# A change to a kernel

A Trainium2 kernel in raw Bass. Each change is traced through the code before it is run; then its result is given, and at the end why.

## The inputs

From the reference program:

~~~python
kernel_name = 'mk_flamingo_gated_d1_seqx_r4_3d3011'
~~~

The reference program's inputs, by name, type and shape:

~~~text
x: float32 [4, 512, 512]
ctx_1024: float32 [4, 512, 256]
g_xattn: float32 [1]
g_ffn: float32 [1]
L0_xattn_in_proj_w: float32 [512, 256]
L0_xattn_conv_w: float32 [512, 4]
L0_xattn_conv_b: float32 [512]
L0_xattn_x_proj_w: float32 [48, 512]
L0_xattn_dt_proj_w: float32 [512, 16]
L0_xattn_dt_proj_b: float32 [512]
L0_xattn_A_log: float32 [512, 16]
L0_xattn_D: float32 [512]
L0_ffn_Wr: float32 [32, 512]
L0_ffn_U: float32 [32, 512, 16]
L0_ffn_V: float32 [32, 16, 512]
L0_ffn_attr: float32 [32, 32]
L0_ffn_Wa: float32 [1, 32]
~~~

## The kernel

This version passes the check below. Parts that the changes do not touch are left out, as marked.

~~~python
from contextlib import ExitStack
import concourse.bass as bass
from concourse import mybir
ALU = mybir.AluOpType
ACT = mybir.ActivationFunctionType
F32 = mybir.dt.float32
I32 = mybir.dt.int32
U32 = mybir.dt.uint32
P = 128
Q = 4
EPS = 1e-5
GATE_EPS = 1e-8
RING = 12
DECAYS = 3
BANKS = 3
U_RING = 6
POOL_SETS = [[2, 5], [2, 4, 6], [2, 4, 6], [1, 3, 5, 7]]
def flamingo(nc, x, ctx_t, g_xattn, g_ffn, in_w_t, conv_w, conv_b, x_w_t, dt_w_t, dt_b, a_log, d_skip,
             router_t, u_w, v_w, attr_t, attr_w, out):
    B, L, E = x.shape
    DM = ctx_t.shape[1]
    KD = DM // P
    DR = dt_w_t.shape[0]
    NS = a_log.shape[1]
    S = router_t.shape[1]
    R = u_w.shape[1] // S
    AD = attr_t.shape[0]
    TAPS = conv_w.shape[1]
    BROW = 32
    PAIRS = NS // 2
    TILES = B * Q
    BLOCKS = B * Q
    H = L // 2
    PHASE = [(b, k, 0, L) for b in range(B - 1) for k in range(Q)]
    PHASE += [(B - 1, k, c0, H) for c0 in (0, H) for k in range(Q)]
    F = len(PHASE)
    LAST = F - 1
    SPLIT = Q * (B - 1)
    EARLY = TILES - 2
    assert L == E == Q * P and S * R == Q * P and TAPS == 4 and NS == 16
    def rows_ready(T):
        return Q * (T // Q + 1) if T < EARLY else F
    def pool_pairs(b):
        return POOL_SETS[b]
    def pe_pairs(b):
        return [p for p in range(PAIRS) if p not in POOL_SETS[b]]
    def by_act(b, p):
        return b > 0 and p == pe_pairs(b)[-1]
    def on_pool(f, n):
        return n // 2 in POOL_SETS[PHASE[f][0]]
    def on_dve(f, n):
        return f == 0 and n < 2
    PE_TILES = [(f, n) for f in range(F) for n in range(NS) if not on_pool(f, n) and not on_dve(f, n)]
    POOL_TILES = [(f, p) for f in range(F) for p in pool_pairs(PHASE[f][0])]
    DIAGONALS = [(0, p) for p in pe_pairs(0)[1:] + [0]]
    DIAGONALS += [(b, p) for b in range(1, B) for p in pe_pairs(b) if not by_act(b, p)]
    by_pe = {tile: i for i, tile in enumerate(PE_TILES)}
    by_pool = {tile: i for i, tile in enumerate(POOL_TILES)}
    PE_LAST = dict(PE_TILES)
    def position(tile):
        return NS * tile[0] + tile[1]
    def first_phase(b):
        return PHASE.index((b, 0, 0, L if b + 1 < B else H))
    STATS = {}
    for T in range(EARLY):
        STATS.setdefault(rows_ready(T) + (0, 0, 1, 2)[T % Q] if rows_ready(T) < F else rows_ready(T), []).append(T)
    TURN = {}
    def pass_through(kind, i):
        TURN[kind, i] = len(TURN)
    pass_through("b", 0)
# ... lines 71 to 84 left out
    HELD = {11: [0, 1], 12: [2, 3], 13: [4, 5], 14: [6], 15: [7]}
    with ExitStack() as ctx:
        def sb(name, shape, dt=F32):
            return ctx.enter_context(nc.sbuf_tensor(name, shape, dt))
        def psum(name, shape):
            return ctx.enter_context(nc.psum_tensor(name, shape, F32))
        def sem(name):
            return ctx.enter_context(nc.semaphore(name))
# ... lines 93 to 108 left out
        v_sb = sb("v_sb", [P, Q, E])
# ... lines 110 to 123 left out
        c_bc = sb("c_bc", [P, NS, L])
# ... lines 125 to 128 left out
        state = sb("state", [P, RING, L])
# ... lines 130 to 151 left out
        hug = sb("hug", [P, S * R])
        hug_t = sb("hug_t", [P, Q, P])
        ot = sb("ot", [P, E])
        out_rows = out.rearrange("b l e -> (b l) e")
        at_sb = hug[0:AD, 0:S]
        wa_wide = hug[0:AD, P:2 * P]
        bc_rows = nc.dram_tensor("bc_rows", [B * 2 * NS, L], F32).ap()
        p_s = [psum(f"p_s{i}", [P, L]) for i in range(BANKS)]
        p_y = psum("p_y", [P, Q, P])
        p_v = psum("p_v", [P, E])
        p_f = psum("p_f", [P, E])
        p_pr = psum("p_pr", [P, L])
# ... lines 164 to 174 left out
        s_cbc = [sem(f"c_broadcast{i}") for i in range(PAIRS)]
        s_out = sem("out_stored")
# ... lines 177 to 189 left out
        pe_v = sem("pe_v")
# ... lines 191 to 194 left out
        ac_turn = sem("act_turn_copied")
# ... lines 196 to 199 left out
        ac_pre = sem("act_residual_placed")
        ac_h = sem("act_h")
        ac_e = sem("act_exp_scores")
        ac_out = sem("act_out")
        ve_tap = sem("dve_taps")
        ve_u = sem("dve_u")
        ve_dl = sem("dve_delta")
        ve_zs = sem("dve_z_statistics")
        ve_du = sem("dve_du")
        ve_dbu = sem("dve_dbu")
        ve_scan = sem("dve_scanned")
        ve_sz = sem("dve_silu_z")
        ve_x2 = sem("dve_gated_y_and_residual")
        ve_fs = sem("dve_residual_statistics")
        ve_top = sem("dve_top")
        ve_g = sem("dve_gates")
        ve_hug = sem("dve_gated_hu")
        po_diag = sem("pool_diagonals")
# ... lines 218 to 220 left out
        po_cs = sem("pool_c_times_state")
# ... lines 222 to 224 left out
        def conv_bank(q):
            return bank_open[q] if q < 5 else p_pr
        def conv_v(q):
            return x2[:, q // Q, q % Q, :] if q < 5 else vsp[:, :]
        def close_place(T, which):
            return c_bc[:, Q * which + T % Q, :]
        def h_of(T):
            return h[:, :] if T < EARLY else close_place(T, 0)
        def ht_of(T):
            return h_t[:, :, :] if T < EARLY else close_place(T, 1).rearrange("p (k m) -> p k m", m=P)
        def hug_of(T):
            return hug[:, :] if T < EARLY else close_place(T, 2)
        def hugt_of(T):
            return hug_t[:, :, :] if T < EARLY else close_place(T, 3).rearrange("p (k m) -> p k m", m=P)
        def ot_of(T):
            return ot[:, :] if T < EARLY else state[:, T % Q, :]
        p_y_rows = p_y[:, :, :].rearrange("p t m -> p (t m)")
        v_close = {14: p_v, 15: p_f}
        hu_close = {14: p_pr, 15: p_s[0]}
        sc_close = {14: p_s[1], 15: p_y_rows}
        turn_close = {15: p_s[2]}
        def v_bank(T):
            return v_close.get(T, p_v)
        def hu_bank(T):
            return hu_close.get(T, p_f)
        def sc_bank(T):
            return sc_close.get(T, p_f)
        def turn_bank(kind, i):
            if kind in ("h", "hug") and i in turn_close:
                return turn_close[i][:, :].rearrange("p (t m) -> p t m", m=P)
            return p_tr
        def x2_of(T):
            return x2[:, T // Q % 2, T % Q, :]
        def slot(g):
            return state[:, g % RING, :]
        def diagonals_of(p):
            return pair_b[:, p, :].rearrange("p (n t m) -> p n t m", n=2, m=P)
        def rows_of_b(p):
            return pair_b[:, p, :].rearrange("p (n l) -> p n l", n=2)
        def broadcasts_of_b(b, p):
            return sum(p in pool_pairs(a) for a in range(b + 1)) + (p == 0)
        ZOPS = 6
        FOPS = 3
        GOPS = 9
        def wait_for_du(eng, f):
            if f:
                eng.wait_ge(po_du, f)
            else:
                eng.wait_ge(ve_du, 1)
        block = ctx.enter_context(nc.Block())
        @block.sync
        def _(eng):
            def load_ctx(b):
                eng.dma_start(cx[:, :, :], ctx_t[b].rearrange("(k p) l -> p k l", p=P)).then_inc(s_cx, 16)
            def load_x(b, k):
                eng.dma_start(xs[:, b % 2, k, :], x[b, k * P:(k + 1) * P, :]).then_inc(s_x[b % 2][k], 16)
            def store_bc(b):
                eng.wait_ge(ac_xd, b + 1)
                eng.dma_start(bc_rows[b * 2 * NS:(b + 1) * 2 * NS, :], xd[BROW:BROW + 2 * NS, :]).then_inc(s_cst, 16)
                eng.wait_ge(s_cst, 16 * (b + 1))
            def broadcast(b, row, dest):
                rows = bc_rows[b * 2 * NS + row:b * 2 * NS + row + 2, :].rearrange("a l -> (a l)")
                return eng.dma_start(dest.rearrange("p a l -> p (a l)"), rows.partition_broadcast(P))
            def broadcast_b(b, p):
                if b:
                    before = first_phase(b) - 1
                    if p in pool_pairs(b - 1):
                        eng.wait_ge(po_dbu, by_pool[before, p] + 1)
                    else:
                        eng.wait_ge(pe_dbu, by_pe[before, 2 * p + 1] + 1)
                broadcast(b, 2 * p, rows_of_b(p)).then_inc(s_bbc[p], 16)
            def broadcast_c(b, p):
                if b:
                    eng.wait_ge(po_cs, PAIRS * (Q * b - 1) + p + 1)
                broadcast(b, NS + 2 * p, c_bc[:, 2 * p:2 * p + 2, :]).then_inc(s_cbc[p], 16)
            def store_out(T):
                eng.wait_ge(ac_out, T + 1)
                eng.dma_start(out_rows[T * P:(T + 1) * P, :], ot_of(T)).then_inc(s_out, 16)
            by_rows = in_w_t.rearrange("(k p) e -> p k e", p=P)
            eng.dma_start(w_in[:, :, 0:P], by_rows[:, :, 0:P]).then_inc(s_first, 16)
            load_ctx(0)
            eng.dma_start(w_in[:, :, P:], by_rows[:, :, P:]).then_inc(s_rest, 16)
            eng.dma_start(cw[:, :, :], conv_w.rearrange("(c p) k -> p c k", p=P)).then_inc(s_conv, 16)
            with nc.allow_non_contiguous_dma(reason="one number for each channel"):
# ... lines 309 to 361 left out
                        load_x(b + 1, j)
                if turning:
                    for p in range(4, PAIRS):
                        broadcast_c(b + 1, p)
            for T in range(EARLY, TILES):
                store_out(T)
            eng.wait_ge(s_out, 16 * TILES)
        @block.gpsimd
        def _(eng):
            eng.memset(w_small[:, :, DR:BROW], 0.0).then_inc(po_k, 1)
            eng.memset(ident[:, :], 0.0).then_inc(po_k, 1)
            eng.memset(one_row[:, :], 0.0).then_inc(po_k, 1)
            eng.memset(eps_c[:, :], EPS).then_inc(po_k, 1)
# ... lines 375 to 382 left out
            def diagonals(b, i):
# ... lines 384 to 388 left out
                if i == 0 or b == 0:
                    eng.wait_ge(ac_turn, TURN["b", b] + 1)
                if b:
                    before = first_phase(b) - 1
# ... lines 393 to 401 left out
            def times_u(f):
                b, k, c0, w = PHASE[f]
                eng.wait_ge(ve_dl, f + 1)
                eng.wait_ge(pe_turn, TURN["du", f - 1] + 1)
                eng.wait_ge(po_dbu, by_pool[f, pool_pairs(b)[0]])
                if f == 1:
                    eng.wait_ge(ve_dbu, 2)
                eng.tensor_tensor(du[:, 0:w], delta[:, f % 2, 0:w], u[:, (Q * b + k) % U_RING, c0:c0 + w],
                                  ALU.mult).then_inc(po_du, 1)
            def times_b(f, p):
                b, k, c0, w = PHASE[f]
# ... lines 413 to 415 left out
                if i >= 2:
                    before, q = POOL_TILES[i - 2]
                    eng.wait_ge(ve_scan, NS * before + 2 * q + 2)
                elif i == 1:
                    eng.wait_ge(ve_scan, 2)
                if p == pool_pairs(b)[0]:
                    wait_for_du(eng, f)
                eng.tensor_tensor(dbu[:, i % 2, :, 0:w], du[:, 0:w].unsqueeze(1).to_broadcast([P, 2, w]),
                                  rows_of_b(p)[:, :, c0:c0 + w], ALU.mult).then_inc(po_dbu, 1)
            def times_c(f, p):
                b, k, c0, w = PHASE[f]
                g = NS * f + 2 * p
                eng.wait_ge(ve_scan, g + 2)
                if k == 0:
                    eng.wait_ge(s_cbc[p], 16 * (b + 1))
                pair = state[:, g % RING:g % RING + 2, 0:w]
                if c0 + w < L:
                    eng.tensor_copy(carry[:, k, 2 * p:2 * p + 2], pair[:, :, w - 1]).then_inc(po_carry, 1)
                    eng.wait_ge(po_carry, PAIRS * (f - SPLIT) + p + 1)
                eng.tensor_tensor(pair, pair, c_bc[:, 2 * p:2 * p + 2, c0:c0 + w], ALU.mult).then_inc(po_cs, 1)
            def scale_of_z(b):
                eng.wait_ge(ve_zs, 2 * Q * (b + 1))
# ... lines 438 to 442 left out
                eng.wait_ge(po_zs, ZOPS * b + 2)
                eng.tensor_tensor(zr[:, b % 2, 0, :], zv[:, 1, :], half[:, :], ALU.mult).then_inc(po_zs, 1)
                eng.tensor_tensor(zv[:, 0, :], zv[:, 1, :], minus_half[:, :], ALU.mult).then_inc(po_zs, 1)
                eng.wait_ge(po_zs, ZOPS * b + 4)
                eng.tensor_tensor(zr[:, b % 2, 1, :], zmv[:, :, 0], zv[:, 0, :], ALU.mult).then_inc(po_zs, 1)
                eng.wait_ge(po_zs, ZOPS * b + 5)
                eng.wait_ge(ac_k, 2)
                eng.tensor_scalar(zr[:, b % 2, 2:4, :], zr[:, b % 2, 0:2, :], gx[:, :], None, ALU.mult).then_inc(po_zs, 1)
            def scale_of_f(T):
                i = T % Q
                eng.wait_ge(ve_fs, FOPS * T + 3)
                if T >= Q:
                    eng.wait_ge(ac_h, T - Q + 1)
                eng.tensor_tensor(fr[:, i, 0:1], fmv[:, i, 1:2], minus_half[:, 0:1], ALU.pow).then_inc(po_fs, 1)
                eng.wait_ge(po_fs, 2 * T + 1)
                eng.tensor_scalar(fr[:, i, 1:2], fmv[:, i, 0:1], fr[:, i, 0:1], -1.0, ALU.mult, ALU.mult).then_inc(po_fs, 1)
# ... lines 459 to 520 left out
        def _(eng):
            def in_projection(q):
                b, e = q // Q, q % Q
                eng.wait_ge(s_cx, 16 * (b + 1))
                if q == 1:
                    eng.wait_ge(s_rest, 16)
                if q >= 5:
                    eng.wait_ge(ve_dl, q - 3)
                for k in range(KD):
                    mm = eng.matmul(conv_bank(q)[:, :], w_in[:, k, e * P:(e + 1) * P], cx[:, k, :],
                                    start=(k == 0), stop=(k == KD - 1))
                mm.then_inc(pe_in, 1)
            def small_projection(b, blocks):
                for k in blocks:
                    eng.wait_ge(ve_u, Q * b + Q if b else k + 1)
                    mm = eng.matmul(p_pr[0:BROW + 2 * NS, :], w_small[:, k, :], u[:, (Q * b + k) % U_RING, :],
                                    start=(k == 0), stop=(k == Q - 1))
                if Q - 1 in blocks:
                    mm.then_inc(pe_xd, 1)
            def dt_projection(f):
                b, e, c0, w = PHASE[f]
                eng.wait_ge(ac_xd, b + 1)
                if f:
                    eng.wait_ge(ve_dl, f)
                if f > 1:
                    eng.wait_ge(ve_u, min(f + Q, BLOCKS))
                eng.matmul(p_pr[:, 0:w], w_dt[:, e * P:(e + 1) * P], xd[0:DR + 1, c0:c0 + w],
                           start=True, stop=True).then_inc(pe_dt, 1)
            def bank_free(kind, i):
                if kind in ("h", "hug") and i in turn_close:
                    if kind == "hug":
                        eng.wait_ge(ac_turn, TURN["h", i] + 1)
                    else:
                        eng.wait_ge(ve_scan, NS * F)
                elif kind == "hug" and i == EARLY:
                    eng.wait_ge(ac_turn, TURN["h", i] + 1)
                elif TURN[kind, i]:
                    eng.wait_ge(ac_turn, TURN[kind, i])
            def turn_b(b):
                eng.wait_ge(ac_xd, b + 1)
                bank_free("b", b)
                for t in range(Q):
                    mm = eng.transpose(p_tr[:, t, 0:NS], xd[BROW:BROW + NS, t * P:(t + 1) * P],
                                       ident[BROW:BROW + NS, BROW:BROW + NS])
                mm.then_inc(pe_turn, 1)
            def turn(kind, i, source, blocks=Q):
                bank_free(kind, i)
                for k in range(blocks):
                    mm = eng.transpose(turn_bank(kind, i)[:, k, :], source[:, k * P:(k + 1) * P], ident[:, :])
                mm.then_inc(pe_turn, 1)
            def turn_du(f):
                wait_for_du(eng, f)
                turn("du", f, du[:, :], PHASE[f][3] // P)
            def turn_sz(f):
                eng.wait_ge(ve_sz, f + 1)
                turn("sz", f, zh[:, :], PHASE[f][3] // P)
            def turn_h(T):
                eng.wait_ge(ac_h, T + 1)
                turn("h", T, h_of(T))
            def turn_gated(T):
                eng.wait_ge(ve_hug, T + 1)
                turn("hug", T, hug_of(T))
            def make_dbu(f, n):
# ... lines 584 to 594 left out
                if g >= BANKS:
                    eng.wait_ge(ve_scan, g - BANKS + 1)
                for t in range(w // P):
                    mm = eng.matmul(p_s[g % BANKS][:, t * P:(t + 1) * P], du_t[:, f % 2, t, :], diagonals_of(n // 2)[:, n % 2, c0 // P + t, :],
                                    start=(t == 0), stop=(t == w // P - 1))
                mm.then_inc(pe_dbu, 1)
            def skip(f):
                eng.wait_ge(ac_skip, f + 1)
                if f:
                    eng.wait_ge(ve_x2, 2 * f)
                else:
                    eng.wait_ge(ac_k, 4)
                for t in range(PHASE[f][3] // P):
                    mm = eng.matmul(p_y[:, t, :], skipped[:, t * P:(t + 1) * P], ident[:, :], is_transpose=True,
                                    start=(t == 0), stop=False)
                mm.then_inc(pe_skip, 1)
            def add_y(f, n):
                eng.wait_ge(po_cs, PAIRS * f + n // 2 + 1)
                blocks = PHASE[f][3] // P
                for t in range(blocks):
                    mm = eng.matmul(p_y[:, t, :], slot(NS * f + n)[:, t * P:(t + 1) * P], ident[:, :], is_transpose=True,
                                    start=False, stop=(n == NS - 1 and t == blocks - 1))
                mm.then_inc(pe_y, 1)
            def scores(T):
                eng.wait_ge(ac_turn, TURN["h", T] + 1)
                if T and T < EARLY:
                    eng.wait_ge(ve_hug, T)
                if T == EARLY:
                    eng.wait_ge(ve_scan, NS * F)
                if T > EARLY:
                    eng.wait_ge(ve_x2, 2 * F)
                for k in range(Q):
                    mm = eng.matmul(sc_bank(T)[:, 0:S], ht_of(T)[:, k, :], router[:, k, :], start=(k == 0), stop=(k == Q - 1))
                mm.then_inc(pe_sc, 1)
            def times_u_weights(T, blocks):
                if 0 in blocks:
                    if T < EARLY:
                        eng.wait_ge(ve_g, GOPS * (T + 1))
                    else:
                        eng.wait_ge(ve_hug, EARLY)
                for k in blocks:
                    mm = eng.matmul(hu_bank(T)[:, :], ht_of(T)[:, k, :], u_sb[:, k, :], start=(k == 0), stop=(k == Q - 1))
                if Q - 1 in blocks:
                    mm.then_inc(pe_hu, 1)
            def times_v(T, blocks):
                if 0 in blocks:
                    eng.wait_ge(ac_pre, T + 1)
                    eng.wait_ge(ac_turn, TURN["hug", T] + 1)
                for k in blocks:
                    mm = eng.matmul(v_bank(T)[:, :], hugt_of(T)[:, k, :], v_sb[:, k, :], start=False, stop=(k == Q - 1),
                                    skip_group_check=True)
                if Q - 1 in blocks:
                    mm.then_inc(pe_v, 1)
            eng.wait_ge(s_first, 16)
            for q in range(Q):
                in_projection(q)
            eng.wait_ge(s_second, 16 * 6)
            eng.wait_ge(po_k, 9)
            small_projection(0, range(Q))
            dt_projection(0)
# ... lines 655 to 657 left out
            for f in range(F):
# ... lines 659 to 664 left out
                for n in range(NS):
# ... lines 666 to 673 left out
                    if n == 1:
                        if f == 0:
                            eng.wait_ge(s_w, 16 * 5)
                            eng.wait_ge(ve_k, 3)
                            eng.matmul(p_y_rows[:, 0:S], wa_wide, at_sb, start=True, stop=True).then_inc(pe_k, 1)
                        if turning:
                            small_projection(b + 1, range(0, 2))
# ... lines 681 to 688 left out
                            scores(mid)
                    if n == 3 and tail >= 0:
                        turn_gated(tail)
                    if n == 4 and f < LAST:
                        dt_projection(f + 1)
                    if n == 5 and tail >= 0:
                        times_v(tail, [0, 1])
                    if n == 6:
                        if turning:
                            turn_b(b + 1)
                        if tail >= 0:
                            times_v(tail, [2])
                    if n == 7 and tail >= 0:
                        times_v(tail, [3])
                    if n == 8 and mid >= 0:
                        times_u_weights(mid, [0, 1])
                    if n == 9 and f + 5 < BLOCKS:
                        in_projection(f + 5)
                    if n == 10 and mid >= 0:
# ... lines 708 to 712 left out
                    if n == 15 and Q <= f < EARLY + Q and f % Q:
                        turn_h(f - Q)
            add_y(LAST, 8)
            turn_sz(LAST)
            for n in range(9, NS):
                add_y(LAST, n)
            turn_h(14)
            scores(14)
            turn_h(15)
            scores(15)
            times_u_weights(14, range(Q))
            times_u_weights(15, range(Q))
            turn_gated(14)
            times_v(14, range(Q))
            turn_gated(15)
            times_v(15, range(Q))
        @block.scalar
        def _(eng):
            def conv_first(q):
                eng.wait_ge(pe_in, q + 1)
                if q >= 5:
                    eng.wait_ge(ve_dl, q - 3)
                eng.activation(conv_v(q), conv_bank(q)[:, :], ACT.Identity, bias=cb[:, q % Q:q % Q + 1],
                               scale=cw[:, q % Q, TAPS - 1:TAPS]).then_inc(ac_cv, 1)
            def tanh_v(q):
                eng.wait_ge(ve_tap, 3 * q + 3)
                eng.activation(conv_bank(q)[:, :], conv_v(q), ACT.Tanh).then_inc(ac_th, 1)
            def copy_small(b):
                eng.wait_ge(pe_xd, b + 1)
                if b:
                    eng.wait_ge(pe_dt, Q * b)
                    eng.wait_ge(s_cst, 16 * b)
                    eng.wait_ge(pe_turn, TURN["b", b - 1] + 1)
                eng.activation(xd[:, :], p_pr[0:BROW + 2 * NS, :], ACT.Identity, bias=one_row[:, :]).then_inc(ac_xd, 1)
            def softplus(f, part):
                w = PHASE[f][3]
                sp = vsp[:, 0:w]
# ... lines 750 to 762 left out
            def copy_turn(kind, i, dest):
                eng.wait_ge(pe_turn, TURN[kind, i] + 1)
                blocks = PHASE[i][3] // P if kind in ("du", "sz") else Q
                bank = turn_bank(kind, i)
                eng.activation(dest, bank[:, :, 0:NS] if kind == "b" else bank[:, 0:blocks, :], ACT.Copy).then_inc(ac_turn, 1)
            def copy_b(b):
                if b:
                    if b > 1:
                        eng.wait_ge(ac_diag, 2 * Q * (b - 1))
                    eng.wait_ge(po_diag, DIAGONALS.index((b, pe_pairs(b)[0])))
                copy_turn("b", b, b_t[:, :, :].rearrange("p n t -> p t n"))
            def copy_du(f):
                if f >= 2:
                    eng.wait_ge(pe_dbu, by_pe[f - 2, PE_LAST[f - 2]] + 1)
                copy_turn("du", f, du_t[:, f % 2, 0:PHASE[f][3] // P, :])
# ... lines 778 to 790 left out
            def decay(f, n):
# ... lines 792 to 799 left out
                else:
                    i = by_pe[f, n]
                    if i >= DECAYS:
                        eng.wait_ge(ve_scan, position(PE_TILES[i - DECAYS]) + 1)
                    to = da[:, i % DECAYS, 0:w]
                eng.activation(to, delta[:, f % 2, 0:w], ACT.Exp, scale=a_neg[:, k, n:n + 1]).then_inc(ac_da, 1)
            def skip(f):
                b, k, c0, w = PHASE[f]
                if f:
                    eng.wait_ge(pe_skip, f)
                eng.activation(skipped[:, 0:w], u[:, (Q * b + k) % U_RING, c0:c0 + w], ACT.Copy,
                               scale=dsk[:, k:k + 1]).then_inc(ac_skip, 1)
            def z_part(f, part):
                b, k, c0, w = PHASE[f]
                source = xs[:, b % 2, k, c0:c0 + w]
                if part == 0:
                    eng.wait_ge(po_zs, ZOPS * (b + 1))
                    eng.wait_ge(s_x[b % 2][k], 16 * (b // 2 + 1))
                    if f:
                        eng.wait_ge(pe_turn, TURN["sz", f - 1] + 1)
                    eng.activation(zh[:, 0:w], source, ACT.Identity, bias=zr[:, b % 2, 3, k:k + 1],
                                   scale=zr[:, b % 2, 2, k:k + 1]).then_inc(ac_z, 1)
                else:
                    if f >= 6:
                        eng.wait_ge(ac_out, f - 5)
                    eng.activation(p_v[:, 0:w], source, ACT.Tanh, bias=zr[:, b % 2, 1, k:k + 1],
                                   scale=zr[:, b % 2, 0, k:k + 1]).then_inc(ac_z, 1)
            def copy_sz(f):
                if f:
                    eng.wait_ge(ve_x2, 2 * f)
                copy_turn("sz", f, sz_t[:, 0:PHASE[f][3] // P, :])
            def normed(T):
                eng.wait_ge(po_fs, 2 * T + 2)
                if T and T < EARLY:
                    eng.wait_ge(pe_turn, TURN["h", T - 1] + 1)
                if T == EARLY:
                    eng.wait_ge(po_cs, PAIRS * F)
                eng.activation(h_of(T), x2_of(T), ACT.Identity, bias=fr[:, T % Q, 1:2],
                               scale=fr[:, T % Q, 0:1]).then_inc(ac_h, 1)
            def place_residual(T):
                if T < EARLY:
                    eng.wait_ge(ve_sz, T + 6)
                else:
                    eng.wait_ge(ve_x2, 2 * F)
                eng.activation(v_bank(T)[:, :], x2_of(T), ACT.Copy).then_inc(ac_pre, 1)
            def copy_h(T):
                if T and T < EARLY:
                    eng.wait_ge(pe_hu, T)
                copy_turn("h", T, ht_of(T))
            def exp_scores(T):
                eng.wait_ge(ve_top, 4 * T + 4)
                if T >= Q:
                    eng.wait_ge(ve_g, GOPS * (T - Q + 1))
                eng.activation(sc_bank(T)[:, S:2 * S], sc_bank(T)[:, 0:S], ACT.Exp, bias=nmx[:, T % Q:T % Q + 1],
                               accum_out=z_sum[:, T % Q:T % Q + 1]).then_inc(ac_e, 1)
            def copy_gated(T):
                if T and T < EARLY:
                    eng.wait_ge(pe_v, T)
                copy_turn("hug", T, hugt_of(T))
            def copy_out(T):
                eng.wait_ge(pe_v, T + 1)
                if T and T < EARLY:
                    eng.wait_ge(s_out, 16 * T)
                if T == EARLY:
                    eng.wait_ge(pe_y, NS * F)
                eng.activation(ot_of(T), v_bank(T)[:, :], ACT.Copy).then_inc(ac_out, 1)
            eng.wait_ge(po_k, 6)
            eng.activation(table[:, :], minus_half[:, 0:1], ACT.Exp)
            eng.wait_ge(ve_k, 2)
            conv_first(0)
            for q in range(1, Q):
                conv_first(q)
                tanh_v(q - 1)
# ... lines 873 to 885 left out
            for f in range(F):
# ... lines 887 to 890 left out
                for n in range(NS):
# ... lines 892 to 903 left out
                        normed(mid)
                    if n == (1 if mid % Q else 2) and mid >= 0:
                        copy_h(mid)
                    if n == 3:
                        if f:
                            copy_sz(f - 1)
                        if tail >= 0:
                            place_residual(tail)
                    if n == 5:
                        if tail >= 0:
                            copy_gated(tail)
                        if turning:
                            copy_small(b + 1)
                    if n == 6 and mid >= 0:
                        exp_scores(mid)
                    ahead = 7 if turning else 6
                    if f < LAST and ahead <= n < ahead + 3:
                        softplus(f + 1, n - ahead)
                    if n == 9:
                        skip(f)
                    if n == 10:
                        if tail >= 0:
                            copy_out(tail)
                        if turning:
                            copy_b(b + 1)
                    if n == 12 and f + 5 < BLOCKS:
                        conv_first(f + 5)
                    if n == 13:
# ... lines 932 to 936 left out
                            copy_du(f + 1)
                        if f + 5 < BLOCKS:
                            tanh_v(f + 5)
                        if Q <= f < EARLY + Q and f % Q:
                            normed(f - Q)
            copy_sz(LAST)
            place_residual(14)
            normed(14)
            copy_h(14)
            normed(15)
            copy_h(15)
            exp_scores(14)
            place_residual(15)
            exp_scores(15)
            copy_gated(14)
            copy_gated(15)
            copy_out(14)
            copy_out(15)
        @block.vector
        def _(eng):
            def tap(q, s):
                if s == 1:
                    eng.wait_ge(ac_cv, q + 1)
                else:
                    eng.wait_ge(ve_tap, 3 * q + s - 1)
                eng.scalar_tensor_tensor(out=conv_v(q)[:, s:], in0=conv_bank(q)[:, 0:L - s],
                                         scalar=cw[:, q % Q, TAPS - 1 - s:TAPS - s], in1=conv_v(q)[:, s:],
                                         op0=ALU.mult, op1=ALU.add).then_inc(ve_tap, 1)
            def silu_u(q):
                eng.wait_ge(ac_th, q + 1)
                if q >= U_RING:
                    eng.wait_ge(ac_skip, q - U_RING + 1)
                eng.scalar_tensor_tensor(out=u[:, q % U_RING, :], in0=conv_bank(q)[:, :], scalar=1.0, in1=conv_v(q),
                                         op0=ALU.add, op1=ALU.mult).then_inc(ve_u, 1)
            def combine(f):
                w = PHASE[f][3]
                eng.wait_ge(ac_sp, 3 * f + 3)
                if f >= 2:
                    eng.wait_ge(ac_da, NS * (f - 1))
                    wait_for_du(eng, f - 2)
                eng.scalar_tensor_tensor(out=delta[:, f % 2, 0:w], in0=p_pr[:, 0:w], scalar=0.0, in1=vsp[:, 0:w],
                                         op0=ALU.max, op1=ALU.add).then_inc(ve_dl, 1)
            def z_statistics(q):
                b, k = q // Q, q % Q
                eng.wait_ge(s_x[b % 2][k], 16 * (b // 2 + 1))
                if q:
                    eng.wait_ge(ve_zs, 2 * q)
                eng.bn_stats(zst[:, :], xs[:, b % 2, k, :]).then_inc(ve_zs, 1)
                eng.wait_ge(ve_zs, 2 * q + 1)
                if b:
                    eng.wait_ge(po_zs, ZOPS * b)
                eng.bn_aggr(zmv[:, k, :], zst[:, :]).then_inc(ve_zs, 1)
            def scan(f, n):
# ... lines 990 to 1003 left out
                if g >= RING:
                    eng.wait_ge(pe_y, g - RING + 1)
                first = 0.0
                if c0:
                    eng.wait_ge(po_carry, PAIRS * (f - Q - SPLIT) + n // 2 + 1)
                    first = carry[:, k, n:n + 1]
                eng.tensor_tensor_scan(slot(g)[:, 0:w], decayed, added, first, ALU.mult, ALU.add).then_inc(ve_scan, 1)
            def first_dbu(n):
                if n == 0:
                    eng.wait_ge(s_bbc[0], 16)
                eng.tensor_tensor(dbu[:, 1, n, :], du[:, :], rows_of_b(0)[:, n, :], ALU.mult).then_inc(ve_dbu, 1)
            def silu_z(f):
                w = PHASE[f][3]
                eng.wait_ge(ac_z, 2 * f + 2)
                eng.scalar_tensor_tensor(out=zh[:, 0:w], in0=p_v[:, 0:w], scalar=1.0, in1=zh[:, 0:w], op0=ALU.add,
                                         op1=ALU.mult).then_inc(ve_sz, 1)
            def gate_y(f, part):
                b, k, c0, w = PHASE[f]
                cols, rows, blocks = slice(k * P, (k + 1) * P), slice(c0 // P, (c0 + w) // P), slice(0, w // P)
                if part == 0:
                    eng.wait_ge(pe_y, NS * (f + 1))
                    eng.wait_ge(ac_turn, TURN["sz", f] + 1)
                    eng.tensor_tensor(p_y[:, blocks, :], p_y[:, blocks, :], sz_t[:, blocks, :], ALU.mult).then_inc(ve_x2, 1)
                else:
                    eng.wait_ge(ve_x2, 2 * f + 1)
                    if b >= 2:
                        eng.wait_ge(ac_pre, Q * (b - 1))
                    if k == 0:
                        for j in range(Q):
                            eng.wait_ge(s_x[b % 2][j], 16 * (b // 2 + 1))
                    eng.tensor_tensor(x2[:, b % 2, rows, cols], p_y[:, blocks, :], xs[:, b % 2, rows, cols],
                                      ALU.add).then_inc(ve_x2, 1)
            def f_statistics(T, part):
                i = T % Q
                if part == 0:
                    eng.wait_ge(ve_x2, 2 * rows_ready(T))
                    eng.bn_stats(fst[:, i, :], x2_of(T)).then_inc(ve_fs, 1)
                elif part == 1:
                    eng.wait_ge(ve_fs, FOPS * T + 1)
                    if T >= Q:
                        eng.wait_ge(po_fs, 2 * (T - Q) + 2)
                    eng.bn_aggr(fmv[:, i, :], fst[:, i, :]).then_inc(ve_fs, 1)
                else:
                    eng.wait_ge(ve_fs, FOPS * T + 2)
                    eng.tensor_scalar(fmv[:, i, 1:2], fmv[:, i, 1:2], EPS, None, ALU.add).then_inc(ve_fs, 1)
            def best_two(T, part):
                sc = sc_bank(T)[:, 0:S]
                i = T % Q
                if part == 0:
                    eng.wait_ge(pe_sc, T + 1)
                    eng.max(top[:, i, :], sc).then_inc(ve_top, 1)
                elif part == 1:
                    eng.wait_ge(ve_top, 4 * T + 1)
                    if T >= Q:
                        eng.wait_ge(ac_e, T - Q + 1)
                    eng.tensor_scalar(nmx[:, i:i + 1], top[:, i, 0:1], -1.0, None, ALU.mult).then_inc(ve_top, 1)
                    eng.max_index(top_i[:, i, :], top[:, i, :], sc).then_inc(ve_top, 1)
                else:
                    eng.wait_ge(ve_top, 4 * T + 3)
                    eng.tensor_copy(top_f[:, i, 0:1], top_i[:, i, 0:1])
                    eng.tensor_copy(top_f[:, i, 1:2], top_i[:, i, 1:2]).then_inc(ve_top, 1)
            def gates(T, part):
                i = T % Q
                bank, a = sc_bank(T), ga[:, i, :]
                ex, e1, em = bank[:, S:2 * S], bank[:, 2 * S:3 * S], bank[:, 3 * S:4 * S]
                made = lambda n: eng.wait_ge(ve_g, GOPS * T + n)
                if part == 0:
                    eng.wait_ge(ac_e, T + 1)
                    eng.wait_ge(ve_top, 4 * T + 4)
                    eng.scalar_tensor_tensor(out=e1, in0=iota_f[:, :], scalar=top_f[:, i, 0:1], in1=ex,
                                             op0=ALU.is_equal, op1=ALU.mult).then_inc(ve_g, 1)
                    eng.scalar_tensor_tensor(out=e2[:, i, :], in0=iota_f[:, :], scalar=top_f[:, i, 1:2], in1=ex,
                                             op0=ALU.is_equal, op1=ALU.mult).then_inc(ve_g, 1)
                elif part == 1:
                    made(2)
                    eng.scalar_tensor_tensor(out=em, in0=e1, scalar=1.0, in1=e2[:, i, :], op0=ALU.mult,
                                             op1=ALU.add, accum_out=a[:, 0:1]).then_inc(ve_g, 1)
                elif part == 2:
                    made(3)
                    eng.tensor_scalar(a[:, 1:2], z_sum[:, i:i + 1], GATE_EPS, a[:, 0:1], ALU.mult, ALU.add).then_inc(ve_g, 1)
                    eng.scalar_tensor_tensor(out=gsc[:, i, :], in0=em, scalar=1.0, in1=aw[:, :], op0=ALU.mult,
                                             op1=ALU.mult, accum_out=a[:, 3:4]).then_inc(ve_g, 1)
                    made(4)
                    eng.reciprocal(a[:, 2:3], a[:, 1:2]).then_inc(ve_g, 1)
                elif part == 3:
                    made(6)
                    eng.tensor_scalar(a[:, 4:5], a[:, 3:4], a[:, 2:3], 0.2, ALU.mult, ALU.mult).then_inc(ve_g, 1)
                elif part == 4:
                    made(7)
                    eng.tensor_scalar(a[:, 5:6], a[:, 4:5], 0.9, a[:, 2:3], ALU.add, ALU.mult).then_inc(ve_g, 1)
                else:
                    made(8)
                    eng.tensor_scalar(gw[:, i, :], em, a[:, 5:6], gf[:, :], ALU.mult, ALU.mult).then_inc(ve_g, 1)
            def gate_hu(T):
                eng.wait_ge(pe_hu, T + 1)
                eng.wait_ge(ve_g, GOPS * (T + 1))
                if T and T < EARLY:
                    eng.wait_ge(pe_turn, TURN["hug", T - 1] + 1)
                if T == 0:
                    eng.wait_ge(pe_k, 1)
                eng.tensor_tensor(hug_of(T).rearrange("p (s r) -> p s r", r=R),
                                  hu_bank(T)[:, :].rearrange("p (s r) -> p s r", r=R),
                                  gw[:, T % Q, :].unsqueeze(2).to_broadcast([P, S, R]), ALU.mult).then_inc(ve_hug, 1)
# ... lines 1107 to 1110 left out
            def taps(q):
                for s in range(1, TAPS):
                    tap(q, s)
# ... lines 1114 to 1132 left out
            for f in range(F):
                mid = f - 5 if f - 5 < EARLY else -1
                for n in range(NS):
# ... lines 1136 to 1188 left out
                    if n == 14:
                        for T in stats[1:]:
                            f_statistics(T, 1)
                        silu_z(f)
                        for T in stats[1:]:
                            f_statistics(T, 2)
                    if n == 15 and f + 5 < BLOCKS:
                        silu_u(f + 5)
            gate_y(LAST, 0)
            gate_y(LAST, 1)
            for part in range(3):
                f_statistics(14, part)
            f_statistics(15, 0)
            f_statistics(15, 1)
            f_statistics(15, 2)
            for T in range(EARLY, TILES):
                for part in range(3):
                    best_two(T, part)
                for part in range(6):
                    gates(T, part)
            gate_hu(14)
            gate_hu(15)
def kernel(**inputs):
    import numpy as _np
    import concourse.bacc as _bacc
    from concourse import mybir as _mybir
    from concourse.bass_utils import run_bass_kernel_spmd as _run
    given = {k: _np.asarray(a) for k, a in inputs.items()}
    s, hdim, r = given["L0_ffn_U"].shape
    arrays = {
        "x": given["x"],
        "ctx_t": given["ctx_1024"].transpose(0, 2, 1),
        "g_xattn": given["g_xattn"],
        "g_ffn": given["g_ffn"],
        "in_w_t": given["L0_xattn_in_proj_w"].T,
        "conv_w": given["L0_xattn_conv_w"],
        "conv_b": given["L0_xattn_conv_b"],
        "x_w_t": given["L0_xattn_x_proj_w"].T,
        "dt_w_t": given["L0_xattn_dt_proj_w"].T,
        "dt_b": given["L0_xattn_dt_proj_b"],
        "a_log": given["L0_xattn_A_log"],
        "d_skip": given["L0_xattn_D"],
        "router_t": given["L0_ffn_Wr"].T,
        "u_w": given["L0_ffn_U"].transpose(1, 0, 2).reshape(hdim, s * r),
        "v_w": given["L0_ffn_V"].reshape(s * r, hdim),
        "attr_t": given["L0_ffn_attr"].T,
        "attr_w": given["L0_ffn_Wa"],
    }
    nc = _bacc.Bacc("TRN2", target_bir_lowering=False, num_devices=1)
    maps, args = {}, []
    for name, a in arrays.items():
        a = _np.ascontiguousarray(a)
        maps[f"in_{name}"] = a
        args.append(nc.dram_tensor(f"in_{name}", a.shape, _mybir.dt.from_np(a.dtype), kind="ExternalInput").ap())
    args.append(nc.dram_tensor("out_0", given["x"].shape, _mybir.dt.float32, kind="ExternalOutput").ap())
    flamingo(nc, *args)
    got = _run(nc, [maps], core_ids=[0])
    return got.results[0]["out_0"]
~~~

## The check

Each version is built for the chip and then run in the instruction-level simulator with its race detector on. The run must end, and the outputs must be finite and agree with the reference within bounds. A version can fail by a data race, a semaphore race, a deadlock, NaN or inf, wrong values, a read of memory that it has not written, or a refusal by the build. The simulator fills memory that was never written with NaN and refuses most reads of bytes that still belong to an earlier tile.

## Change 1, to the kernel above

~~~diff
--- before.py
+++ after.py
@@ -61,6 +61,10 @@
         return NS * tile[0] + tile[1]
     def first_phase(b):
         return PHASE.index((b, 0, 0, L if b + 1 < B else H))
+    C_BY_DVE = [(LAST, 4), (LAST, 7)]
+    C_BY_POOL = [(f, p) for f in range(F) for p in range(PAIRS) if (f, p) not in C_BY_DVE]
+    c_by_dve = {pair: i for i, pair in enumerate(C_BY_DVE)}
+    c_by_pool = {pair: i for i, pair in enumerate(C_BY_POOL)}
     STATS = {}
     for T in range(EARLY):
         STATS.setdefault(rows_ready(T) + (0, 0, 1, 2)[T % Q] if rows_ready(T) < F else rows_ready(T), []).append(T)
@@ -208,6 +212,7 @@
         ve_du = sem("dve_du")
         ve_dbu = sem("dve_dbu")
         ve_scan = sem("dve_scanned")
+        ve_cs = sem("dve_c_times_state")
         ve_sz = sem("dve_silu_z")
         ve_x2 = sem("dve_gated_y_and_residual")
         ve_fs = sem("dve_residual_statistics")
@@ -239,7 +244,7 @@
         def ot_of(T):
             return ot[:, :] if T < EARLY else state[:, T % Q, :]
         p_y_rows = p_y[:, :, :].rearrange("p t m -> p (t m)")
-        v_close = {14: p_v, 15: p_f}
+        v_close = {14: p_f, 15: p_v}
         hu_close = {14: p_pr, 15: p_s[0]}
         sc_close = {14: p_s[1], 15: p_y_rows}
         turn_close = {15: p_s[2]}
@@ -247,6 +252,8 @@
             return v_close.get(T, p_v)
         def hu_bank(T):
             return hu_close.get(T, p_f)
+        def last_bank(cols):
+            return p_v if cols.start == 0 else p_pr
         def sc_bank(T):
             return sc_close.get(T, p_f)
         def turn_bank(kind, i):
@@ -295,11 +302,16 @@
                 broadcast(b, 2 * p, rows_of_b(p)).then_inc(s_bbc[p], 16)
             def broadcast_c(b, p):
                 if b:
-                    eng.wait_ge(po_cs, PAIRS * (Q * b - 1) + p + 1)
+                    eng.wait_ge(po_cs, c_by_pool[first_phase(b) - 1, p] + 1)
                 broadcast(b, NS + 2 * p, c_bc[:, 2 * p:2 * p + 2, :]).then_inc(s_cbc[p], 16)
             def store_out(T):
                 eng.wait_ge(ac_out, T + 1)
-                eng.dma_start(out_rows[T * P:(T + 1) * P, :], ot_of(T)).then_inc(s_out, 16)
+                if T < TILES - 1:
+                    eng.dma_start(out_rows[T * P:(T + 1) * P, :], ot_of(T)).then_inc(s_out, 16)
+                else:
+                    eng.dma_start(out_rows[T * P:(T + 1) * P, 0:H], ot_of(T)[:, 0:H]).then_inc(s_out, 16)
+                    eng.wait_ge(ac_out, T + 2)
+                    eng.dma_start(out_rows[T * P:(T + 1) * P, H:E], ot_of(T)[:, H:E]).then_inc(s_out, 16)
             by_rows = in_w_t.rearrange("(k p) e -> p k e", p=P)
             eng.dma_start(w_in[:, :, 0:P], by_rows[:, :, 0:P]).then_inc(s_first, 16)
             load_ctx(0)
@@ -365,7 +377,7 @@
                         broadcast_c(b + 1, p)
             for T in range(EARLY, TILES):
                 store_out(T)
-            eng.wait_ge(s_out, 16 * TILES)
+            eng.wait_ge(s_out, 16 * (TILES + 1))
         @block.gpsimd
         def _(eng):
             eng.memset(w_small[:, :, DR:BROW], 0.0).then_inc(po_k, 1)
@@ -424,6 +436,8 @@
                                   rows_of_b(p)[:, :, c0:c0 + w], ALU.mult).then_inc(po_dbu, 1)
             def times_c(f, p):
                 b, k, c0, w = PHASE[f]
+                if (f, p) in c_by_dve:
+                    return
                 g = NS * f + 2 * p
                 eng.wait_ge(ve_scan, g + 2)
                 if k == 0:
@@ -609,7 +623,10 @@
                                     start=(t == 0), stop=False)
                 mm.then_inc(pe_skip, 1)
             def add_y(f, n):
-                eng.wait_ge(po_cs, PAIRS * f + n // 2 + 1)
+                if (f, n // 2) in c_by_dve:
+                    eng.wait_ge(ve_cs, c_by_dve[f, n // 2] + 1)
+                else:
+                    eng.wait_ge(po_cs, c_by_pool[f, n // 2] + 1)
                 blocks = PHASE[f][3] // P
                 for t in range(blocks):
                     mm = eng.matmul(p_y[:, t, :], slot(NS * f + n)[:, t * P:(t + 1) * P], ident[:, :], is_transpose=True,
@@ -632,6 +649,7 @@
                         eng.wait_ge(ve_g, GOPS * (T + 1))
                     else:
                         eng.wait_ge(ve_hug, EARLY)
+                        eng.wait_ge(ac_turn, TURN["h", T] + 1)
                 for k in blocks:
                     mm = eng.matmul(hu_bank(T)[:, :], ht_of(T)[:, k, :], u_sb[:, k, :], start=(k == 0), stop=(k == Q - 1))
                 if Q - 1 in blocks:
@@ -645,6 +663,13 @@
                                     skip_group_check=True)
                 if Q - 1 in blocks:
                     mm.then_inc(pe_v, 1)
+            def times_v_last(T, cols):
+                eng.wait_ge(ac_pre, T + 1 if cols.start == 0 else T + 2)
+                eng.wait_ge(ac_turn, TURN["hug", T] + 1)
+                for k in range(Q):
+                    mm = eng.matmul(last_bank(cols)[:, cols], hugt_of(T)[:, k, :], v_sb[:, k, cols], start=False,
+                                    stop=(k == Q - 1), skip_group_check=True)
+                mm.then_inc(pe_v, 1)
             eng.wait_ge(s_first, 16)
             for q in range(Q):
                 in_projection(q)
@@ -692,13 +717,14 @@
                     if n == 4 and f < LAST:
                         dt_projection(f + 1)
                     if n == 5 and tail >= 0:
-                        times_v(tail, [0, 1])
+                        if f < LAST:
+                            times_v(tail, [0, 1])
                     if n == 6:
                         if turning:
                             turn_b(b + 1)
-                        if tail >= 0:
+                        if tail >= 0 and f < LAST:
                             times_v(tail, [2])
-                    if n == 7 and tail >= 0:
+                    if n == 7 and tail >= 0 and f < LAST:
                         times_v(tail, [3])
                     if n == 8 and mid >= 0:
                         times_u_weights(mid, [0, 1])
@@ -716,16 +742,22 @@
             turn_sz(LAST)
             for n in range(9, NS):
                 add_y(LAST, n)
+            times_v(13, [0, 1, 2])
             turn_h(14)
+            times_v(13, [3])
             scores(14)
             turn_h(15)
+            times_u_weights(14, [0, 1])
             scores(15)
-            times_u_weights(14, range(Q))
-            times_u_weights(15, range(Q))
+            times_u_weights(14, [2, 3])
+            times_u_weights(15, [0, 1])
             turn_gated(14)
-            times_v(14, range(Q))
+            times_u_weights(15, [2, 3])
+            times_v(14, [0, 1])
             turn_gated(15)
-            times_v(15, range(Q))
+            times_v(14, [2, 3])
+            times_v_last(15, slice(0, H))
+            times_v_last(15, slice(H, E))
         @block.scalar
         def _(eng):
             def conv_first(q):
@@ -821,7 +853,7 @@
                                    scale=zr[:, b % 2, 2, k:k + 1]).then_inc(ac_z, 1)
                 else:
                     if f >= 6:
-                        eng.wait_ge(ac_out, f - 5)
+                        eng.wait_ge(ac_out, f - 5 if f < LAST else f - 6)
                     eng.activation(p_v[:, 0:w], source, ACT.Tanh, bias=zr[:, b % 2, 1, k:k + 1],
                                    scale=zr[:, b % 2, 0, k:k + 1]).then_inc(ac_z, 1)
             def copy_sz(f):
@@ -833,15 +865,22 @@
                 if T and T < EARLY:
                     eng.wait_ge(pe_turn, TURN["h", T - 1] + 1)
                 if T == EARLY:
-                    eng.wait_ge(po_cs, PAIRS * F)
+                    eng.wait_ge(po_cs, len(C_BY_POOL))
+                    eng.wait_ge(ve_cs, len(C_BY_DVE))
                 eng.activation(h_of(T), x2_of(T), ACT.Identity, bias=fr[:, T % Q, 1:2],
                                scale=fr[:, T % Q, 0:1]).then_inc(ac_h, 1)
             def place_residual(T):
                 if T < EARLY:
-                    eng.wait_ge(ve_sz, T + 6)
+                    eng.wait_ge(ve_sz, T + 6 if T + 7 < F else F)
                 else:
                     eng.wait_ge(ve_x2, 2 * F)
                 eng.activation(v_bank(T)[:, :], x2_of(T), ACT.Copy).then_inc(ac_pre, 1)
+            def place_residual_last(T, cols):
+                if cols.start == 0:
+                    eng.wait_ge(ac_out, EARLY)
+                else:
+                    eng.wait_ge(ve_hug, EARLY + 1)
+                eng.activation(last_bank(cols)[:, cols], x2_of(T)[:, cols], ACT.Copy).then_inc(ac_pre, 1)
             def copy_h(T):
                 if T and T < EARLY:
                     eng.wait_ge(pe_hu, T)
@@ -863,6 +902,9 @@
                 if T == EARLY:
                     eng.wait_ge(pe_y, NS * F)
                 eng.activation(ot_of(T), v_bank(T)[:, :], ACT.Copy).then_inc(ac_out, 1)
+            def copy_out_last(T, cols):
+                eng.wait_ge(pe_v, T + 1 if cols.start == 0 else T + 2)
+                eng.activation(ot_of(T)[:, cols], last_bank(cols)[:, cols], ACT.Copy).then_inc(ac_out, 1)
             eng.wait_ge(po_k, 6)
             eng.activation(table[:, :], minus_half[:, 0:1], ACT.Exp)
             eng.wait_ge(ve_k, 2)
@@ -907,7 +949,7 @@
                     if n == 3:
                         if f:
                             copy_sz(f - 1)
-                        if tail >= 0:
+                        if tail >= 0 and f < LAST:
                             place_residual(tail)
                     if n == 5:
                         if tail >= 0:
@@ -922,7 +964,7 @@
                     if n == 9:
                         skip(f)
                     if n == 10:
-                        if tail >= 0:
+                        if tail >= 0 and f < LAST:
                             copy_out(tail)
                         if turning:
                             copy_b(b + 1)
@@ -940,18 +982,22 @@
                         if Q <= f < EARLY + Q and f % Q:
                             normed(f - Q)
             copy_sz(LAST)
-            place_residual(14)
+            place_residual(13)
             normed(14)
             copy_h(14)
             normed(15)
             copy_h(15)
             exp_scores(14)
-            place_residual(15)
+            copy_out(13)
+            place_residual(14)
+            place_residual_last(15, slice(0, H))
             exp_scores(15)
             copy_gated(14)
+            place_residual_last(15, slice(H, E))
             copy_gated(15)
             copy_out(14)
-            copy_out(15)
+            copy_out_last(15, slice(0, H))
+            copy_out_last(15, slice(H, E))
         @block.vector
         def _(eng):
             def tap(q, s):
@@ -1012,6 +1058,14 @@
                 if n == 0:
                     eng.wait_ge(s_bbc[0], 16)
                 eng.tensor_tensor(dbu[:, 1, n, :], du[:, :], rows_of_b(0)[:, n, :], ALU.mult).then_inc(ve_dbu, 1)
+            def times_c(f, p):
+                b, k, c0, w = PHASE[f]
+                g = NS * f + 2 * p
+                eng.wait_ge(ve_scan, g + 2)
+                if k == 0:
+                    eng.wait_ge(s_cbc[p], 16 * (b + 1))
+                pair = state[:, g % RING:g % RING + 2, 0:w]
+                eng.tensor_tensor(pair, pair, c_bc[:, 2 * p:2 * p + 2, c0:c0 + w], ALU.mult).then_inc(ve_cs, 1)
             def silu_z(f):
                 w = PHASE[f][3]
                 eng.wait_ge(ac_z, 2 * f + 2)
@@ -1192,8 +1246,11 @@
                         silu_z(f)
                         for T in stats[1:]:
                             f_statistics(T, 2)
+                    if n % 2 and n < 15 and (f, (n - 1) // 2) in c_by_dve:
+                        times_c(f, (n - 1) // 2)
                     if n == 15 and f + 5 < BLOCKS:
                         silu_u(f + 5)
+            times_c(LAST, 7)
             gate_y(LAST, 0)
             gate_y(LAST, 1)
             for part in range(3):
@@ -1201,12 +1258,15 @@
             f_statistics(15, 0)
             f_statistics(15, 1)
             f_statistics(15, 2)
-            for T in range(EARLY, TILES):
-                for part in range(3):
-                    best_two(T, part)
-                for part in range(6):
-                    gates(T, part)
+            for part in range(3):
+                best_two(14, part)
+            for part in range(6):
+                gates(14, part)
+            for part in range(3):
+                best_two(15, part)
             gate_hu(14)
+            for part in range(6):
+                gates(15, part)
             gate_hu(15)
 def kernel(**inputs):
     import numpy as _np
~~~

### Trace

1. Hunks in order.
 - `C_BY_DVE`, `C_BY_POOL` and their index maps: pairs (LAST,4) and (LAST,7) leave the Pool engine.
 - `ve_cs`: new semaphore.
 - `v_close`: tile 14 uses p_f, tile 15 p_v. `last_bank`: p_v or p_pr.
 - `broadcast_c`: po_cs threshold by index.
 - `store_out`: tile 15 in two halves, final s_out count 16*(TILES+1).
 - Pool `times_c` returns for the two pairs. `add_y` picks ve_cs or po_cs.
 - `times_u_weights`: extra ac_turn wait. `times_v_last`: new.
 - PE loop: tile 13's `times_v` moves out of phase LAST; the PE tail is reordered.
 - Scalar: thresholds of `z_part`, `normed`, `place_residual`; new `place_residual_last`, `copy_out_last`; tile 13's residual and copy-out move to the tail.
 - Vector: `times_c` at n=9 and after the loop; `gates(15)` after `gate_hu(14)`.

2. Numbers: B=4, Q=4, L=512, H=256. PHASE has 12+8=20 entries, so F=20, LAST=19, SPLIT=12, TILES=16, EARLY=14. LAST is (3, 3, 256, 256). The printed deferral of 13 matches tail=f-6 at f=19, and mid is -1 there.

3. po_cs counts. `C_BY_POOL` has 160-2=158 entries. For f<19 the index is 8f+p, so `broadcast_c(1,0)` waits 8*3+0+1=25 as before, and b=3 waits 8*11+p+1. In phase 19, p=0..3 give 153..156, p=5 gives 157 and p=6 gives 158. `normed(14)` waits `len(C_BY_POOL)`=158 and `len(C_BY_DVE)`=2. Each total is reachable and equals all multiplications, so h's write into c_bc[:,2] follows every reader of c_bc.

4. Vector `times_c(19,4)`: g=312, state slots 0 and 1, c_bc[:,8:10,256:512]. It waits `ve_scan` 314, which is the scan of n=9. The lines placing that scan in the loop are left out; the insertion stands after the n==14 code of the same iteration. `times_c(19,7)` has g=318, slots 6 and 7, waits 320, and is issued after the loop. Both are in-place products of two SBUF inputs on all 128 partitions, legal on VectorE and starting in the same quadrant.

5. Does VectorE know that c_bc was loaded? k is 3, so `s_cbc` is not waited. The chain is: Pool waits `s_cbc[p]` at 64 in phase 12, increments po_cs, PE's add_y(12,...) waits that and increments pe_y, and a scan in phase 19 waits `pe_y, g - RING + 1`, at least 293 for g=304. That covers all of phase 12. The missing carry copy is also harmless: `c0 + w < L` is 512<512, false.

6. add_y for n=8,9 waits ve_cs 1; n=14,15 wait ve_cs 2. Could a scan wait behind a product that waits for it? The last scan, g=319, needs pe_y 308, i.e. add_y(19,3), which uses Pool's pair 1. Vector's n=9 product needs only its own scans. `times_c(LAST, 7)` precedes `gate_y(LAST,0)`, whose pe_y 320 needs it. No cycle.

7. p_v around the end. `z_part(19,1)` writes tanh into p_v[:,0:256] after ac_out 13, so after tile 12's copy-out. Tile 13's residual used to be in p_v by then, but is now deferred. `place_residual(13)` tests 20<20, false, and waits ve_sz 20, so silu_z(19) has finished reading the tanh. For T=12 the threshold stays 18. The rest of `z_part` is partly left out.

8. Tile 13. `copy_gated(13)` stays at n=5 and waits pe_v 13; hug_t is not reused, since tiles 14 and 15 use c_bc[:,14] and c_bc[:,15]. Its reader `times_v(13,[0,1,2])` waits ac_pre 14, made after `copy_sz(LAST)`. That needs turn_sz(LAST), issued on PE before add_y(LAST,9). `copy_out(13)` waits pe_v 14 and s_out 208, reached by stores 0..12. It writes ot only then.

9. Turn order: both PE and Scalar keep sz19, h14, h15, hug14, hug15, so TURN indices keep their meaning. p_tr for h14 waits the preceding turn's copy; hug14 waits h14's copy; h15 and hug15 use p_s[2].

10. PE tail against the others. turn_h(14) needs ac_h 15: po_fs 30, from gate_y(LAST), whose pe_y 320 was issued earlier. scores(14) writes p_s[1] after ve_scan 320. times_u_weights(14) writes p_pr after the same scans, hence after combine(19) read p_pr; the new ac_turn wait covers ht of 14. scores(15) writes p_y after ve_x2 40. times_u_weights(15) writes p_s[0] after h15's copy. Two groups left open across other matmuls lie in different banks, so a `start=True` elsewhere clears none of their bits.

11. Vector tail: best_two(14), gates(14), best_two(15), gate_hu(14), gates(15), gate_hu(15). ve_top reaches 60 then 64; ve_g 135 then 144. `exp_scores(15)` needs ve_top 64, which no longer waits on anything from gates(15). gate_hu(14) needs pe_hu 15 only. Tiles use i=2 and 3, so top, nmx, e2 and gw do not overlap. gates(15) in p_y waits ac_e 16.

12. Residual of 14 in p_f. Are tile 13's readers of p_f done? Scalar passed `copy_gated(13)`, which waited turn_gated(13), which waited ve_hug 14, i.e. gate_hu(13). Are the bits set? hu(13) wrote all 512 columns of p_f, and nothing with `start=True` follows there. The Trainium skill's PSUM page says a non-first matmul adds where the bit is set and that ScalarE writes do not change bits, so the seed is kept.

13. Residual of 15, first half: p_v[:,0:256] after ac_out 14, so copy_out(13) has read the bank. Bits in p_v have stayed set through times_v of the earlier tiles, tile 13 included. Second half: p_pr[:,256:512] waits ve_hug 15, the end of gate_hu(14)'s read. hu(14) wrote p_pr full width, leaving every bit set. x2 of tile 15 is final, since `place_residual(14)` waited ve_x2 40 on the same queue.

14. ac_pre goes 14, 15, 16, 17; times_v(14) waits 15, `times_v_last` 16 and 17. pe_v goes 14, 15, 16, 17; copy_out(14) waits 15 and the halves 16 and 17. PE writing p_pr while Scalar reads p_v is two banks, so no collision.

15. Cycle check on PE: turn_gated(14) waits gate_hu(14); times_v(14,[0,1]) waits copy_gated(14), behind exp_scores(15), which needs scores(15), already issued. turn_gated(15) waits gate_hu(15), which needs hu(15), issued before it, and exp_scores(15). copy_gated(15) stands ahead of copy_out(14), whose remaining matmuls [2,3] follow turn_gated(15) with no new wait. It ends.

16. Stores: ac_out 14 for tile 13, 15 for 14, then 16 and 17 for the halves. Increments total 15+2=17 times 16=272, the final wait. state[:,2] and state[:,3] are written after pe_y 320, so after PE read them.

17. Weighing: no fault found in printed lines. The riskiest new access is the split tile-15 residual in p_pr, closed by `eng.wait_ge(ve_hug, EARLY + 1)` and by hu(14)'s full-width bits; next is the early tanh in p_v, closed by ve_sz 20. What remains is an unseen po_cs wait or an unseen scan placement. The forecast is a pass.

Verdict before the run: it passes the check (chance of passing: 88 in 100).

### Result

The version passed the check. It also gave the right result on a Trainium2 chip.

## Why change 1 passed

A near version failed with a data race:

~~~text
PsumBankConflict: PSUM bank conflict (core 0): Activation READ(p_v) and the earlier PE WRITE(p_v) both use PSUM bank 4, partitions 0-31, and nothing orders them: the earlier instruction is PE instruction #2257 and engine Activation is only synchronized with PE instructions through #2253.
Prior Instruction I-4247 :  PE Matmult out=[dt.float32@p_v_set+256:[[512, 128], [1, 256]]] in=[dt.float32@v_sb_set+1792:[[2048, 128], [1, 256]], dt.float32@c_bc_set+8064:[[8192, 128], [1, 128]]] start_tensor_calc=False stop_tensor_calc=True tile_size=(128, 128) tile_position=(0, 0)  update:S[pe_v]++1
[cut]
~~~

From that version to this one:

~~~diff
--- before.py
+++ after.py
@@ -253,4 +253,6 @@
         def hu_bank(T):
             return hu_close.get(T, p_f)
+        def last_bank(cols):
+            return p_v if cols.start == 0 else p_pr
         def sc_bank(T):
             return sc_close.get(T, p_f)
@@ -663,9 +665,8 @@
                     mm.then_inc(pe_v, 1)
             def times_v_last(T, cols):
-                if cols.start == 0:
-                    eng.wait_ge(ac_pre, T + 1)
-                    eng.wait_ge(ac_turn, TURN["hug", T] + 1)
+                eng.wait_ge(ac_pre, T + 1 if cols.start == 0 else T + 2)
+                eng.wait_ge(ac_turn, TURN["hug", T] + 1)
                 for k in range(Q):
-                    mm = eng.matmul(v_bank(T)[:, cols], hugt_of(T)[:, k, :], v_sb[:, k, cols], start=False,
+                    mm = eng.matmul(last_bank(cols)[:, cols], hugt_of(T)[:, k, :], v_sb[:, k, cols], start=False,
                                     stop=(k == Q - 1), skip_group_check=True)
                 mm.then_inc(pe_v, 1)
@@ -874,7 +875,11 @@
                 else:
                     eng.wait_ge(ve_x2, 2 * F)
-                if T == TILES - 1:
+                eng.activation(v_bank(T)[:, :], x2_of(T), ACT.Copy).then_inc(ac_pre, 1)
+            def place_residual_last(T, cols):
+                if cols.start == 0:
                     eng.wait_ge(ac_out, EARLY)
-                eng.activation(v_bank(T)[:, :], x2_of(T), ACT.Copy).then_inc(ac_pre, 1)
+                else:
+                    eng.wait_ge(ve_hug, EARLY + 1)
+                eng.activation(last_bank(cols)[:, cols], x2_of(T)[:, cols], ACT.Copy).then_inc(ac_pre, 1)
             def copy_h(T):
                 if T and T < EARLY:
@@ -900,5 +905,5 @@
             def copy_out_last(T, cols):
                 eng.wait_ge(pe_v, T + 1 if cols.start == 0 else T + 2)
-                eng.activation(ot_of(T)[:, cols], v_bank(T)[:, cols], ACT.Copy).then_inc(ac_out, 1)
+                eng.activation(ot_of(T)[:, cols], last_bank(cols)[:, cols], ACT.Copy).then_inc(ac_out, 1)
             eng.wait_ge(po_k, 6)
             eng.activation(table[:, :], minus_half[:, 0:1], ACT.Exp)
@@ -986,7 +991,8 @@
             copy_out(13)
             place_residual(14)
-            place_residual(15)
+            place_residual_last(15, slice(0, H))
             exp_scores(15)
             copy_gated(14)
+            place_residual_last(15, slice(H, E))
             copy_gated(15)
             copy_out(14)
~~~

The riskiest place is the overlap of tile 15's two halves. PE issues the second `times_v_last` right after the first, while Activation's first `copy_out_last` waits only for `T + 1`, that is `pe_v` 16. The line that keeps it right is `return p_v if cols.start == 0 else p_pr`: PE then writes `p_pr` while Activation reads `p_v`.

The near version used `v_bank(T)[:, cols]` for both halves. Its message names `p_v_set+256` with 256 columns and `v_sb_set+1792`. That is k=3 of the second half, PE #2257. Activation was synchronized only through #2253, four matmuls earlier. The columns are disjoint, but the bank and quadrant are shared. The PSUM skill page and the message both state that rule.

The move also needs `p_pr` to be free and its bits set. `eng.wait_ge(ve_hug, EARLY + 1)` puts the residual after `gate_hu(14)` has read the bank. `times_u_weights(14)` wrote all 512 columns there, and no later `start=True` touches it, so `start=False` adds to the residual. The `ac_pre` thresholds 16 and 17 order each half's residual before its matmuls.

The trace in hindsight. The forecast was right. Step 14 decided it ("is two banks, so no collision"), with step 13 for the second half's residual and bits.

Two wordings in step 11 are false. "gate_hu(14) needs pe_hu 15 only": the code also waits `ve_g` at 9*15=135, which the same queue reaches earlier. "no longer waits on anything from gates(15)": `best_two(15)` preceded `gates(15)` before the change too, so `exp_scores(15)` never did. Step 7 says that the rest of `z_part` is partly left out, but its body is printed in full; only its calls are left out. Step 10 counts two groups left open across other matmuls, but from `turn_h(14)` on there are four: `times_v(13)`, `times_u_weights(14)`, `times_u_weights(15)` and `times_v(14)`. None of these alters the verdict.

Steps 2, 4 and 9 lean on left-out lines: the definition of `tail`, the scan placement and most of `TURN`. The pass settles those doubts, and the unseen `po_cs` wait of step 17, for the simulator; the chip run gave the right result.

To carry over. When a result is split into column halves so that one half is copied out while PE computes the other, check that the halves lie in different PSUM banks, and that the second bank is free and its written-bits set before a seed is placed there for `start=False` matmuls.
